# A change to a kernel

A Trainium2 kernel in raw Bass. Each change is traced through the code before it is run; then its result is given, and at the end why.

## The inputs

From the reference program:

~~~python
kernel_name = 'mk_gnn_resnorm_d1_gnn_r8_6d634c'
_drawn_inputs = setup_inputs
def setup_inputs(seed: int=0):
    np.random.seed(seed)
    _w = jnp.asarray
    def _rec_inputs():
        import jax
        import jax.numpy as jnp
        _gk = jax.random.key(seed)
        x = -0.000202 + 1 * jax.random.normal(jax.random.fold_in(_gk, 1), (12500, 64), jnp.float32)
        src = jax.random.randint(jax.random.fold_in(_gk, 2), (400000,), 0, 12500, jnp.int32)
        dst = jnp.minimum((12500 * jax.random.uniform(jax.random.fold_in(_gk, 3), (400000,)) ** 2.0).astype(jnp.int32), 99999)
        _o = jnp.argsort(dst, stable=True)
        src = src[_o]
        dst = dst[_o]
        edge_attr_64 = -8.47137e-05 + 0.99988 * jax.random.normal(jax.random.fold_in(_gk, 11), (400000, 64), jnp.float32)
        return (x, src, dst, edge_attr_64)
    x, src, dst, edge_attr_64 = _rec_inputs()
    def _L0_gnn_setup():
        import jax, jax.numpy as jnp
        import numpy as np
        D = 64
        N_ATOMS = 12500
        N_BONDS = 187500
        def _gated_mlp(x, W1, b1, W2, b2, G1, g1, G2, g2):
            h = jax.nn.silu(x @ W1 + b1)
            h = jax.nn.silu(h @ W2 + b2)
            g = jax.nn.silu(x @ G1 + g1)
            g = jax.nn.sigmoid(g @ G2 + g2)
            return h * g
        key = jax.random.key(seed)
        ks = jax.random.split(key, 8)
        s = 1.0 / np.sqrt(D)
        return {'atom_features': jax.random.normal(ks[0], (N_ATOMS, D), jnp.float32), 'bond_features': jax.random.normal(ks[1], (N_BONDS, D), jnp.float32), 'W1': jax.random.normal(ks[2], (D, D), jnp.float32) * s, 'b1': jnp.zeros((D,), jnp.float32), 'W2': jax.random.normal(ks[3], (D, D), jnp.float32) * s, 'b2': jnp.zeros((D,), jnp.float32), 'G1': jax.random.normal(ks[4], (D, D), jnp.float32) * s, 'g1': jnp.zeros((D,), jnp.float32), 'G2': jax.random.normal(ks[5], (D, D), jnp.float32) * s, 'g2': jnp.zeros((D,), jnp.float32), 'bond_atom_indices': jax.random.randint(ks[6], (N_BONDS, 2), 0, N_ATOMS, jnp.int32)}
    _L0_gnn_all = _L0_gnn_setup()
    _L0_gnn_in = {k: v for k, v in _L0_gnn_all.items() if k in ('W1', 'b1', 'W2', 'b2', 'G1', 'g1', 'G2', 'g2')}
    del _L0_gnn_all
    return {'x': x, 'src': src, 'dst': dst, 'edge_attr_64': edge_attr_64, 'L0_gnn_W1': _L0_gnn_in['W1'], 'L0_gnn_b1': _L0_gnn_in['b1'], 'L0_gnn_W2': _L0_gnn_in['W2'], 'L0_gnn_b2': _L0_gnn_in['b2'], 'L0_gnn_G1': _L0_gnn_in['G1'], 'L0_gnn_g1': _L0_gnn_in['g1'], 'L0_gnn_G2': _L0_gnn_in['G2'], 'L0_gnn_g2': _L0_gnn_in['g2']}
def setup_inputs(seed=0):
    import zlib
    import numpy as np
    out = dict(_drawn_inputs(seed))
    spreads = {'L0_gnn_b1': (0.0, 0.1),
     'L0_gnn_b2': (0.0, 0.1),
     'L0_gnn_g1': (0.0, 0.327),
     'L0_gnn_g2': (0.0, 0.1)}
    factors = {}
    for name, (base, spread) in spreads.items():
        noise = np.random.default_rng([zlib.crc32(name.encode()), seed]).standard_normal(out[name].shape)
        drawn = base * np.exp(spread * noise) if base else spread * noise
        out[name] = jnp.asarray(drawn.astype(out[name].dtype))
    for name, factor in factors.items():
        out[name] = (out[name] * factor).astype(out[name].dtype)
    return out
~~~

## The kernel

This version passes the check below.

~~~python
import numpy as np
import concourse.bass as bass
from concourse import mybir
from contextlib import ExitStack
P = 128
D = 64
NODES = 12500
EDGES = 400000
TILE = 128
TILES = 4
HALF = TILE * TILES
CHUNK = 2 * HALF
BODY = 4
CHUNKS = -(-EDGES // (CHUNK * BODY)) * BODY
HALVES = 2 * CHUNKS
WINDOW = 48
BLOCKS = -(-NODES // P)
NODES_PAD = BLOCKS * P
SUM_COLS = -(-NODES_PAD // WINDOW) * WINDOW
LEAD = 2
SLOTS = 4
ZEROS = SUM_COLS // 3, SUM_COLS * 2 // 3
WINDOWS = SUM_COLS // WINDOW
LAST_BASE = SUM_COLS - WINDOW
FINAL = 7
FINALS = BLOCKS // FINAL
DIRECT = 2
EPS = 1e-5
assert (FINAL + 1) * D <= HALF
assert FINALS * FINAL == BLOCKS and CHUNKS % BODY == 0 and CHUNKS <= HALF
assert BLOCKS == CHUNKS // BODY and FINALS % 2 == 0 and DIRECT == 2
def build(nc, x_nodes, x_edges, dst_firsts, dst_tiles, first_weights, second_weights, b_first, b_second, out):
    fp32, bf16, i32 = mybir.dt.float32, mybir.dt.bfloat16, mybir.dt.int32
    ALU, ACT, AX = mybir.AluOpType, mybir.ActivationFunctionType, mybir.AxisListType
    def exists(c):
        return not isinstance(c, int) or 0 <= c < CHUNKS
    def wait(eng, sem, value):
        if not isinstance(value, int) or value > 0:
            eng.wait_ge(sem, value)
    def pipeline(eng, step):
        for s in range(-LEAD, BODY):
            step(0, s)
        with eng.Fori(1, CHUNKS // BODY - 1) as j:
            for s in range(BODY):
                step(j, s)
        for s in range(BODY + LEAD):
            step(CHUNKS // BODY - 1, s)
    with ExitStack() as ctx:
        def sb(name, shape, dt=fp32):
            return ctx.enter_context(nc.sbuf_tensor(name, shape, dt))
        def ps(name, shape):
            return ctx.enter_context(nc.psum_tensor(name, shape, fp32))
        def sem(name):
            return ctx.enter_context(nc.semaphore(name))
        w1g1 = sb("w1g1", [P, P])
        w2g2 = sb("w2g2", [P, D])
        b1g1 = sb("b1g1", [P, 1])
        bias_two = sb("bias_two", [P, 2, D])
        warm_rows = sb("warm_rows", [P, P], bf16)
        iota = sb("iota", [P, WINDOW])
        fold = sb("fold", [P, D])
        x_in = [sb(f"x_in{s}", [P, HALF]) for s in range(SLOTS)]
        hidden = [sb(f"hidden{s}", [P, 2, HALF]) for s in range(2)]
        silu = [sb(f"silu{s}", [P, 2 * TILES, D]) for s in range(2)]
        gate = [sb(f"gate{s}", [P, 2 * TILES, D]) for s in range(2)]
        msg = [sb(f"msg{s}", [P, 2 * TILES, D]) for s in range(2)]
        onehot = [sb(f"onehot{s}", [P, 2 * TILES, WINDOW]) for s in range(2)]
        dst_t = sb("dst_t", [P, CHUNKS, 2 * TILES], i32)
        dst_first = sb("dst_first", [P, CHUNKS], i32)
        base = sb("base", [P, CHUNKS], i32)
        dst_starts = sb("dst_starts", [1, 2, CHUNKS], i32)
        starts = sb("starts", [1, 2, CHUNKS], i32)
        rel_ends = sb("rel_ends", [P, 2, CHUNKS])
        above = sb("above", [P, CHUNKS])
        outside = sb("outside", [P, HALF], bf16)
        chunk_outside = sb("chunk_outside", [1, CHUNKS], i32)
        most_outside = sb("most_outside", [1, 1], i32)
        rel = sb("rel", [P, CHUNKS, 2 * TILES], i32)
        target = sb("target", [P, 1, 2 * TILES])
        staged = [sb(f"staged{s}", [P, 2, WINDOW]) for s in range(BODY)]
        sums = sb("sums", [P, SUM_COLS])
        x_t = sb("x_t", [D, P])
        fours = sb("fours", [D, 1])
        y = sb("y", [P, BLOCKS, D])
        sq = [sb(f"sq{s}", [P, FINAL, D]) for s in range(2)]
        stat = sb("stat", [P, 3, BLOCKS])
        eps = sb("eps", [P, 1])
        warm = sb("warm", [1, 1])
        p_first = [ps(f"p_first{s}", [P, 2, HALF]) for s in range(2)]
        p_second = [ps(f"p_second{s}", [P, 2, 2 * TILES, D]) for s in range(2)]
        w1_in, w2_in, b1_in = sem("w1_in"), sem("w2_in"), sem("b1_in")
        x_loaded = [sem(f"x_loaded{s}") for s in range(SLOTS)]
        dst_t_in = sem("dst_t_in")
        firsts_in, starts_in, base_ready, starts_ready = sem("firsts_in"), sem("starts_in"), sem("base_ready"), sem("starts_ready")
        fours_ready, x_t_in, x_scaled, x_added = sem("fours_ready"), sem("x_t_in"), sem("x_scaled"), sem("x_added")
        eps_ready = sem("eps_ready")
        iota_ready, consts = sem("iota_ready"), sem("consts")
        warm_rows_ready = sem("warm_rows_ready")
        first_begun, second_begun, seg_begun = sem("first_begun"), sem("second_begun"), sem("seg_begun")
        sums_zero, sums_third_zero = sem("sums_zero"), sem("sums_third_zero")
        first_rel_ready, rel_ready, rel_ended = sem("first_rel_ready"), sem("rel_ready"), sem("rel_ended")
        outside_step, outside_counted = sem("outside_step"), sem("outside_counted")
        chunk_outside_ready, most_ready = sem("chunk_outside_ready"), sem("most_ready")
        first_done, hidden_ready = sem("first_done"), sem("hidden_ready")
        second_done, silu_ready, gate_ready = sem("second_done"), sem("silu_ready"), sem("gate_ready")
        onehot_ready, msg_ready = sem("onehot_ready"), sem("msg_ready")
        biased, act_biased = sem("biased"), sem("act_biased")
        bias_two_in, second_warm = sem("bias_two_in"), sem("second_warm")
        w_biased = sem("sweep_biased")
        seg_done, sums_staged, sums_added = sem("seg_done"), sem("sums_staged"), sem("sums_added")
        w_x, w_first = sem("sweep_x"), sem("sweep_first")
        w_hidden, w_second, w_silu, w_gate = sem("sweep_hidden"), sem("sweep_second"), sem("sweep_silu"), sem("sweep_gate")
        w_msg, w_half = sem("sweep_msg"), sem("sweep_half")
        w_target, w_onehot, w_seg, w_added = sem("sweep_target"), sem("sweep_onehot"), sem("sweep_seg"), sem("sweep_added")
        swept = sem("swept")
        fold_done, y_copied = sem("fold_done"), sem("y_copied")
        squared, summed, std_ready, rstd_ready = sem("squared"), sem("summed"), sem("std_ready"), sem("rstd_ready")
        normed, direct_normed = sem("normed"), sem("direct_normed")
        stored = sem("stored")
        def folded(f):
            banks = [p[:, o, :, :].rearrange("p t d -> p (t d)") for p in p_second for o in range(2)]
            banks += [p[:, o, :] for p in p_first for o in range(2)]
            return banks[f % 8][:, 0:FINAL * D]
        def is_direct(f):
            return f % DIRECT == 1
        def directs(f):
            return sum(is_direct(g) for g in range(f + 1))
        def copies(f):
            return f + 1 - directs(f)
        def sweep(eng, chunk_work, sems, before=None, after=None, settle=None, finish=None):
            eng.wait_ge(most_ready, 1)
            most = eng.value_load(most_outside[0:1, 0:1])
            def work():
                if before:
                    before()
                eng.wait_ge(chunk_outside_ready, 1)
                with eng.Fori(0, CHUNKS) as c:
                    wide = eng.value_load(chunk_outside[0:1, bass.ds(c, 1)])
                    with eng.If(wide > 0):
                        chunk_work(c)
                    with eng.Else():
                        settle(c) if settle else eng.drain()
                        for sem, by in sems:
                            eng.sem_inc(sem, by)
                if after:
                    after()
            if finish:
                with eng.If(most < 1):
                    finish()
                with eng.Else():
                    work()
                    finish()
            else:
                with eng.If(most > 0):
                    work()
        def norm(eng, f, source, normed):
            cols = slice(f * FINAL, (f + 1) * FINAL)
            eng.tensor_tensor(y[:, cols, :], source,
                              stat[:, 2, cols].rearrange("p (b o) -> p b o", o=1).broadcast_to([P, FINAL, D]),
                              ALU.mult).then_inc(normed, 1)
        block = ctx.enter_context(nc.Block())
        @block.sync
        def _(sp):
            def load_x(j, s):
                sp.dma_start(x_in[s][:, :], x_edges[:, bass.ds(j * SLOTS + s, 1), :].rearrange("p a n -> p (a n)"))\
                  .then_inc(x_loaded[s], 16)
            def load_dst_t(j):
                part = bass.ds(j * BODY, BODY)
                sp.dma_start(dst_t[:, part, :], dst_tiles[:, part, :]).then_inc(dst_t_in, 16)
            def load_nodes(b):
                sp.dma_start(x_t[:, :], x_nodes[:, bass.ds(b, 1), :].rearrange("d a n -> d (a n)")).then_inc(x_t_in, 16)
            load_x(0, 0)
            load_x(0, 1)
            load_dst_t(0)
            for h in range(2):
                sp.dma_start(dst_first[D * h:D * h + D, :], dst_firsts[h:h + 1].rearrange("o c -> (o c)")
                             .partition_broadcast(D)).then_inc(firsts_in, 16)
            sp.dma_start(dst_starts[:, :, :].rearrange("p h c -> p (h c)"), dst_firsts.rearrange("(o h) c -> o (h c)", o=1))\
              .then_inc(starts_in, 16)
            load_x(0, 2)
            load_x(0, 3)
            load_nodes(0)
            for j in range(1, 3):
                for s in range(SLOTS):
                    sp.wait_ge(first_done, (j - 1) * SLOTS + s + 1)
                    load_x(j, s)
                sp.wait_ge(first_rel_ready, 1)
                wait(sp, rel_ready, j - 1)
                load_dst_t(j)
                sp.wait_ge(x_added, j)
                load_nodes(j)
            with sp.Fori(3, CHUNKS // SLOTS - 1) as j:
                for s in range(SLOTS):
                    sp.wait_ge(first_done, j * SLOTS + (s + 1 - SLOTS))
                    load_x(j, s)
                sp.wait_ge(rel_ready, j - 1)
                load_dst_t(j)
                sp.wait_ge(x_added, j)
                load_nodes(j)
            for s in range(SLOTS):
                sp.wait_ge(first_done, CHUNKS - 2 * SLOTS + s + 1)
                load_x(CHUNKS // SLOTS - 1, s)
            sp.wait_ge(rel_ready, CHUNKS // BODY - 2)
            load_dst_t(CHUNKS // BODY - 1)
            sp.wait_ge(x_added, BLOCKS - 1)
            load_nodes(BLOCKS - 1)
            def chunk_work(c):
                sp.wait_ge(w_added, c * WINDOWS + 1)
                sp.dma_start(x_in[0][:, :], x_edges[:, bass.ds(c, 1), :].rearrange("p a n -> p (a n)"))\
                  .then_inc(w_x, 16)
            def before():
                sp.wait_ge(sums_added, HALVES)
                sp.sem_inc(w_x, 16)
            sweep(sp, chunk_work, [(w_x, 16)], before, settle=lambda c: sp.wait_ge(w_x, c * 16 + 16))
            for f in range(FINALS):
                if is_direct(f):
                    sp.wait_ge(direct_normed, directs(f))
                else:
                    sp.wait_ge(normed, copies(f))
                sp.dma_start(out[:, f * FINAL:(f + 1) * FINAL, :], y[:, f * FINAL:(f + 1) * FINAL, :])\
                  .then_inc(stored, 16)
            sp.wait_ge(stored, 16 * FINALS)
        @block.gpsimd
        def _(pool):
            pool.memset(warm_rows[:, :], 1.0).then_inc(warm_rows_ready, 1)
            pool.memset(fours[:, :], 4.0).then_inc(fours_ready, 1)
            pool.memset(eps[:, :], 4 * EPS).then_inc(eps_ready, 1)
            pool.iota(iota[:, :], [[1, WINDOW]], base=0, channel_multiplier=0,
                      allow_small_or_imprecise_dtypes=True).then_inc(iota_ready, 1)
            pool.memset(sums[:, ZEROS[0]:ZEROS[1]], 0.0).then_inc(sums_zero, 1)
            pool.wait_ge(starts_in, 16)
            pool.tensor_scalar(starts[:, :, :], dst_starts[:, :, :], 0.0, float(LAST_BASE), ALU.max, ALU.min)\
                .then_inc(starts_ready, 1)
            pool.memset(sums[:, ZEROS[1]:], 0.0).then_inc(sums_zero, 1)
            def window_starts(c):
                return nc.values_load_multi_w_load_instructions(
                    starts[0:1, :, bass.ds(c, 1)].rearrange("p h o -> p (h o)"), engines=[mybir.EngineType.Pool],
                    min_val=0, max_val=LAST_BASE,
                    skip_runtime_bounds_check_because="bases() clamps every start on the chip")[1]
            def add_nodes(b, added):
                pool.wait_ge(x_t_in, b * 16 + 16)
                pool.tensor_tensor(x_t[:, :], x_t[:, :], fours[:, :].broadcast_to([D, P]), ALU.mult).then_inc(x_scaled, 1)
                cols = bass.ds(b * P, P)
                pool.wait_ge(x_scaled, b + 1)
                wait(pool, sums_added, added)
                pool.tensor_tensor(sums[0:D, cols], sums[0:D, cols], x_t[:, :], ALU.add).then_inc(x_added, 1)
            def relative(j):
                chunks = bass.ds(j * BODY, BODY)
                pool.wait_ge(dst_t_in, j * 16 + 16)
                pool.tensor_tensor(rel[:, chunks, :], dst_t[:, chunks, :],
                                   base[:, chunks].rearrange("p (c o) -> p c o", o=1).broadcast_to([P, BODY, 2 * TILES]),
                                   ALU.subtract).then_inc(rel_ready, 1)
            def add(b, s):
                c = b * BODY + s
                if isinstance(b, int) and c == 0:
                    add_nodes(0, 0)
                at = window_starts(c)
                pool.wait_ge(sums_staged, c + 1)
                for h in range(2):
                    if s == 0 and h == 0:
                        pool.wait_ge(x_added, b + 1)
                    if s == 2 and h == 0 and not (isinstance(b, int) and b in (0, BLOCKS - 1)):
                        pool.wait_ge(x_added, b + 2)
                    wait(pool, sums_added, c * 2 + h)
                    pool.tensor_tensor(sums[:, bass.ds(at[h], WINDOW)], sums[:, bass.ds(at[h], WINDOW)],
                                       staged[s % BODY][:, h, :], ALU.add).then_inc(sums_added, 1)
                if s == 1 and not (isinstance(b, int) and b == BLOCKS - 1):
                    if isinstance(b, int) and b == 0:
                        pool.wait_ge(base_ready, 2)
                    relative(b + 1)
                if isinstance(b, int) and b == 0:
                    if s == 3:
                        add_nodes(1, 2 * BODY)
                elif s == 1 and not (isinstance(b, int) and b == BLOCKS - 1):
                    add_nodes(b + 1, b * (2 * BODY) + 4)
            pool.wait_ge(sums_zero, 2)
            pool.wait_ge(sums_third_zero, 1)
            pool.wait_ge(fours_ready, 1)
            pool.wait_ge(starts_ready, 1)
            for s in range(BODY):
                add(0, s)
            pool.memset(fold[:, :], -1 / D).then_inc(consts, 1)
            pool.wait_ge(consts, 1)
            for h in range(2):
                pool.affine_select(out=fold[:, :], in_=fold[:, :], compare_op=ALU.not_equal, fill=1 - 1 / D,
                                   base=-D * h, pattern=[[-1, D]], channel_multiplier=1).then_inc(consts, 1)
                pool.wait_ge(consts, 2 + h)
            with pool.Fori(1, CHUNKS // BODY - 1) as j:
                for s in range(BODY):
                    add(j, s)
            for s in range(BODY):
                add(BLOCKS - 1, s)
            for f in range(FINALS):
                if not is_direct(f):
                    pool.wait_ge(rstd_ready, f // 2 + 1)
                    pool.wait_ge(y_copied, copies(f))
                    norm(pool, f, y[:, f * FINAL:(f + 1) * FINAL, :], normed)
        @block.scalar
        def _(act):
            act.dma_start(w1g1[:, :], first_weights).then_inc(w1_in, 16)
            act.dma_start(b1g1[:, :], b_first).then_inc(b1_in, 16)
            act.dma_start(bias_two[:, :, :].rearrange("p k d -> p (k d)"), b_second.rearrange("k d -> (k d)")
                          .partition_broadcast(P)).then_inc(bias_two_in, 16)
            act.wait_ge(warm_rows_ready, 1)
            act.activation(warm[:, :], warm_rows[0:1, 0:1], ACT.Silu)
            act.dma_start(w2g2[:, :], second_weights).then_inc(w2_in, 16)
            def first(s, hidden_ready):
                act.activation(hidden[s % 2][:, :, :], p_first[s % 2][:, :, :], ACT.Silu, bias=b1g1[:, 0:1])\
                   .then_inc(hidden_ready, 1)
            def second(s, silu_ready, gate_ready):
                act.activation(silu[s % 2][:, :, :], p_second[s % 2][:, 0, :, :], ACT.Silu).then_inc(silu_ready, 1)
                act.activation(gate[s % 2][:, :, :], p_second[s % 2][:, 1, :, :], ACT.Tanh, scale=0.5).then_inc(gate_ready, 1)
            def step(j, s):
                c = j * BODY + s
                if exists(c):
                    act.wait_ge(second_done, c + 1)
                    wait(act, msg_ready, c - 1)
                    second(s, silu_ready, gate_ready)
                if exists(c - 1):
                    act.wait_ge(seg_done, c)
                    if not isinstance(c, int) or c >= BODY:
                        act.wait_ge(sums_added, c * 2 + 2 - 2 * BODY)
                    act.activation(staged[(s - 1) % BODY][:, :, :], p_first[(s - 1) % 2][:, :, 0:WINDOW], ACT.Copy)\
                       .then_inc(sums_staged, 1)
                if exists(c + 2):
                    if isinstance(j, int) and c == -2:
                        act.wait_ge(b1_in, 16)
                    act.wait_ge(first_done, c + 3)
                    first(s + 2, hidden_ready)
                if s == 3 and exists(c + 2):
                    if isinstance(j, int) and j == 0:
                        act.wait_ge(bias_two_in, 16)
                    act.wait_ge(silu_ready, c + 1)
                    act.activation(p_second[s % 2][:, 0, :, :], bias_two[:, 0, :].rearrange("p (k d) -> p k d", k=1)
                                   .broadcast_to([P, 2 * TILES, D]), ACT.Copy).then_inc(act_biased, 1)
            pipeline(act, step)
            def chunk_work(c):
                act.wait_ge(w_first, c + 1)
                first(0, w_hidden)
                act.wait_ge(w_second, c + 1)
                second(0, w_silu, w_gate)
            sweep(act, chunk_work, [(w_hidden, 1), (w_silu, 1), (w_gate, 1)])
            act.activation(warm[:, :], warm_rows[0:1, 0:1], ACT.Sqrt)
            act.wait_ge(eps_ready, 1)
            for f in range(FINALS + 1):
                if f < FINALS:
                    act.wait_ge(fold_done, f + 1)
                    if f >= 2:
                        act.wait_ge(summed, f - 1)
                    act.activation(sq[f % 2][:, :, :].rearrange("p b d -> p (b d)"), folded(f), ACT.Square, scale=0.125)\
                       .then_inc(squared, 1)
                    if not is_direct(f):
                        act.activation(y[:, f * FINAL:(f + 1) * FINAL, :].rearrange("p b d -> p (b d)"), folded(f), ACT.Copy)\
                           .then_inc(y_copied, 1)
                if f and f % 2 == 0:
                    cols = slice((f - 2) * FINAL, f * FINAL)
                    act.wait_ge(summed, f)
                    act.activation(stat[:, 1, cols], stat[:, 0, cols], ACT.Sqrt, bias=eps[:, 0:1]).then_inc(std_ready, 1)
        @block.vector
        def _(dve):
            def hot(s, relative, onehot_ready):
                dve.tensor_tensor(onehot[s % 2][:, :, :],
                                  iota[:, :].rearrange("p (o w) -> p o w", o=1).broadcast_to([P, 2 * TILES, WINDOW]),
                                  relative.rearrange("p h (i o) -> p (h i) o", o=1)
                                  .broadcast_to([P, 2 * TILES, WINDOW]),
                                  ALU.is_equal).then_inc(onehot_ready, 1)
            def message(s, msg_ready):
                dve.scalar_tensor_tensor(msg[s % 2][:, :, :], gate[s % 2][:, :, :], 1.0, silu[s % 2][:, :, :],
                                         ALU.add, ALU.mult).then_inc(msg_ready, 1)
            def preset(s, o, biased):
                dve.tensor_copy(p_second[s % 2][:, o, :, :], bias_two[:, o, :].rearrange("p (k d) -> p k d", k=1)
                                .broadcast_to([P, 2 * TILES, D])).then_inc(biased, 1)
            def gated(c, s):
                dve.wait_ge(silu_ready, c + 1)
                dve.wait_ge(gate_ready, c + 1)
                message(s, msg_ready)
            def step(j, s):
                c = j * BODY + s
                if isinstance(j, int) and c == -2:
                    dve.memset(sums[:, 0:ZEROS[0]], 0.0).then_inc(sums_third_zero, 1)
                    dve.wait_ge(firsts_in, 32)
                    bases(slice(0, BODY))
                    dve.wait_ge(bias_two_in, 16)
                    dve.wait_ge(second_warm, 1)
                    for k in range(2):
                        for o in range(2):
                            preset(k, o, biased)
                    dve.wait_ge(dst_t_in, 16)
                    dve.wait_ge(base_ready, 1)
                    relative_first()
                    dve.wait_ge(iota_ready, 1)
                if exists(c):
                    presets = exists(c + 2)
                    if presets and s != 3:
                        dve.wait_ge(silu_ready, c + 1)
                        preset(s, 0, biased)
                    gated(c, s)
                    if presets:
                        preset(s, 1, biased)
                if exists(c + 1):
                    if isinstance(j, int) and c == -1:
                        dve.wait_ge(first_rel_ready, 1)
                    if s == 3:
                        dve.wait_ge(rel_ready, j + 1)
                    wait(dve, seg_done, c)
                    hot(s + 1, rel[:, bass.ds(c + 1, 1), :], onehot_ready)
                if exists(c) and s == 0:
                    rel_extremes(j)
                if isinstance(j, int) and c == 1:
                    bases(slice(BODY, CHUNKS))
                if isinstance(j, int) and c == CHUNKS - 3:
                    flag_outside()
                if isinstance(j, int) and c == CHUNKS - 1:
                    most()
            def relative_first():
                dve.tensor_tensor(rel[:, 0:BODY, :], dst_t[:, 0:BODY, :],
                                  base[:, 0:BODY].rearrange("p (c o) -> p c o", o=1).broadcast_to([P, BODY, 2 * TILES]),
                                  ALU.subtract).then_inc(first_rel_ready, 1)
            def bases(part):
                dve.tensor_scalar(base[:, part], dst_first[:, part], 0.0, float(LAST_BASE), ALU.max, ALU.min)\
                   .then_inc(base_ready, 1)
            def rel_extremes(j):
                chunks = bass.ds(j * BODY, BODY)
                dve.tensor_reduce(rel_ends[:, 0, chunks], rel[:, chunks, :], AX.X, ALU.max).then_inc(rel_ended, 1)
                dve.tensor_reduce(rel_ends[:, 1, chunks], rel[:, chunks, :], AX.X, ALU.min).then_inc(rel_ended, 1)
            def flag_outside():
                dve.wait_ge(rel_ended, 2 * (CHUNKS // BODY))
                dve.tensor_scalar(above[:, :], rel_ends[:, 0, :], float(WINDOW - 1), None, ALU.is_gt)\
                   .then_inc(outside_step, 1)
                dve.wait_ge(outside_step, 1)
                dve.memset(outside[:, CHUNKS:], 0.0).then_inc(outside_step, 1)
                dve.scalar_tensor_tensor(outside[:, 0:CHUNKS], rel_ends[:, 1, :], 0.0, above[:, :], ALU.is_lt, ALU.add)\
                   .then_inc(outside_step, 1)
            def most():
                dve.wait_ge(outside_counted, 1)
                dve.tensor_copy(chunk_outside[:, :], p_second[0][0:1, 0, :, :].rearrange("p t d -> p (t d)")[:, 0:CHUNKS]).then_inc(chunk_outside_ready, 1)
                dve.tensor_reduce(most_outside[:, :], p_second[0][0:1, 0, :, :].rearrange("p t d -> p (t d)")[:, 0:CHUNKS], AX.X, ALU.max).then_inc(most_ready, 1)
            pipeline(dve, step)
            def chunk_work(c):
                chunk = bass.ds(c, 1)
                dve.wait_ge(w_target, c * (3 + WINDOWS) + 1)
                dve.tensor_scalar(target[:, :, :], rel[:, chunk, :], float(WINDOW), float(1 << 20),
                                  ALU.is_lt, ALU.mult).then_inc(w_target, 1)
                dve.wait_ge(w_target, c * (3 + WINDOWS) + 2)
                dve.scalar_tensor_tensor(target[:, :, :], rel[:, chunk, :], 0.0, target[:, :, :],
                                         ALU.is_ge, ALU.mult).then_inc(w_target, 1)
                dve.wait_ge(w_target, c * (3 + WINDOWS) + 3)
                dve.tensor_tensor(target[:, :, :], target[:, :, :], dst_t[:, chunk, :], ALU.add).then_inc(w_target, 1)
                dve.wait_ge(w_silu, c + 1)
                dve.wait_ge(w_gate, c + 1)
                for o in range(2):
                    preset(0, o, w_biased)
                message(0, w_msg)
                with dve.Fori(0, WINDOWS) as w:
                    n = c * WINDOWS + w
                    dve.wait_ge(w_target, c * (3 + WINDOWS) + w + 4)
                    hot(0, target[:, :, :], w_onehot)
                    dve.wait_ge(w_onehot, n + 1)
                    dve.tensor_scalar(target[:, :, :], target[:, :, :], float(WINDOW), None, ALU.subtract)\
                       .then_inc(w_target, 1)
                    dve.wait_ge(w_seg, n + 1)
                    window = bass.ds(w * WINDOW, WINDOW)
                    dve.tensor_tensor(sums[:, window], sums[:, window], p_first[1][:, 0, 0:WINDOW], ALU.add)\
                       .then_inc(w_half, 1)
                    dve.wait_ge(w_half, n + 1)
                    dve.tensor_tensor(sums[:, window], sums[:, window], p_first[1][:, 1, 0:WINDOW], ALU.add)\
                       .then_inc(w_added, 1)
            def before():
                dve.wait_ge(sums_added, HALVES)
                for o in range(2):
                    preset(0, o, w_biased)
                dve.sem_inc(w_added, 1)
                dve.sem_inc(w_target, 1)
            sweep(dve, chunk_work, [(w_target, 3 + WINDOWS), (w_biased, 2), (w_msg, 1), (w_onehot, WINDOWS),
                                    (w_half, WINDOWS), (w_added, WINDOWS)], before,
                  after=lambda: dve.drain().then_inc(swept, 1))
            def variance(f):
                cols = slice(f * FINAL, (f + 1) * FINAL)
                dve.wait_ge(squared, f + 1)
                dve.tensor_reduce(stat[:, 0, cols], sq[f % 2][:, :, :], AX.X, ALU.add).then_inc(summed, 1)
            def inverse(n):
                cols = slice(2 * n * FINAL, (2 * n + 2) * FINAL)
                dve.wait_ge(std_ready, n + 1)
                dve.reciprocal(stat[:, 2, cols], stat[:, 1, cols]).then_inc(rstd_ready, 1)
            def direct(f):
                dve.wait_ge(rstd_ready, f // 2 + 1)
                norm(dve, f, folded(f).rearrange("p (b d) -> p b d", d=D), direct_normed)
            for f in range(FINALS + 1):
                if f < FINALS:
                    variance(f)
                if f and f % 2 == 0:
                    inverse(f // 2 - 1)
                    direct(f - 1)
        @block.tensor
        def _(pe):
            def keep_warm(n):
                for _ in range(n):
                    pe.matmul(p_first[0][:, 0, :], warm_rows[:, :],
                              warm_rows[:, :].rearrange("p (o n) -> p o n", o=1).broadcast_to([P, TILES, P]),
                              start=True, stop=True, skip_group_check=True)
            pe.wait_ge(warm_rows_ready, 1)
            for n in range(4):
                warm = pe.matmul(p_second[n // 2][:, n % 2, :, :].rearrange("p t d -> p (t d)"), warm_rows[:, :],
                                 warm_rows[:, :].rearrange("p (o n) -> p o n", o=1).broadcast_to([P, TILES, P]),
                                 start=True, stop=True, skip_group_check=True)
            warm.then_inc(second_warm, 1)
            keep_warm(4)
            pe.wait_ge(w1_in, 16)
            def first(s, first_done):
                pe.sem_inc(first_begun, 1)
                for h in range(2):
                    rows = slice(D * h, D * h + D)
                    for o in range(2):
                        to = slice(D * o, D * o + D)
                        last = pe.matmul(p_first[s % 2][to, h, :], w1g1[rows, to], x_in[s % SLOTS][rows, :],
                                         start=True, stop=True)
                last.then_inc(first_done, 1)
            def second(s, second_done):
                pe.sem_inc(second_begun, 1)
                for t in range(2 * TILES):
                    edges = slice(t * D, t * D + D)
                    for o in range(2):
                        rows = slice(D * o, D * o + D)
                        for h in range(2):
                            last = pe.matmul(p_second[s % 2][D * h:D * h + D, o, t, :], hidden[s % 2][rows, h, edges],
                                             w2g2[rows, :], start=False, stop=True, skip_group_check=True)
                last.then_inc(second_done, 1)
            def segment(s, p_seg, seg_done):
                pe.sem_inc(seg_begun, 1)
                for t in range(2 * TILES):
                    to = slice(D * (t % 2), D * (t % 2) + D)
                    for h in range(2):
                        edges = slice(D * h, D * h + D)
                        last = pe.matmul(p_seg[to, h, 0:WINDOW], msg[s % 2][edges, t, :], onehot[s % 2][edges, t, :],
                                         start=(t < 2), stop=(t >= 2 * TILES - 2), skip_group_check=True)
                last.then_inc(seg_done, 1)
            def presets(j, s):
                j, s = j + s // BODY, s % BODY
                first = isinstance(j, int) and j == 0
                return j * (2 * BODY - 1) + 2 * (s + 1) + (1 if s == 0 and not first else 0)
            def begin():
                for c in range(4):
                    if c > 1:
                        if c == 2:
                            pe.wait_ge(w2_in, 16)
                        pe.wait_ge(hidden_ready, c - 1)
                        pe.wait_ge(biased, presets(0, c - 2))
                        second(c - 2, second_done)
                    pe.wait_ge(x_loaded[c], 16)
                    first(c, first_done)
            def sums_of(c, s):
                pe.wait_ge(onehot_ready, c + 1)
                pe.wait_ge(msg_ready, c + 1)
                if not isinstance(c, int) or c + 2 < CHUNKS:
                    pe.wait_ge(hidden_ready, c + 3)
                if isinstance(c, int) and c >= CHUNKS - 2:
                    pe.wait_ge(sums_staged, c - 1)
                segment(s, p_first[s % 2], seg_done)
            begin()
            with pe.Fori(0, CHUNKS // BODY - 1) as j:
                for s in range(BODY):
                    c = j * BODY + s
                    sums_of(c, s)
                    pe.wait_ge(biased, presets(j, s + 2))
                    if s == 3:
                        pe.wait_ge(act_biased, j + 1)
                    pe.wait_ge(gate_ready, c + 1)
                    second(s + 2, second_done)
                    pe.wait_ge(sums_staged, c + 1)
                    pe.wait_ge(x_loaded[s], j * 16 + 32)
                    first(s + 4, first_done)
            for s in range(BODY):
                c = CHUNKS - BODY + s
                if s == 3:
                    pe.wait_ge(gate_ready, CHUNKS - 1)
                    pe.wait_ge(outside_step, 3)
                    pe.matmul(p_second[0][:, 0, :, :].rearrange("p t d -> p (t d)"), warm_rows[:, :],
                              outside[:, :], start=True, stop=True, skip_group_check=True).then_inc(outside_counted, 1)
                sums_of(c, s)
                if s < 2:
                    pe.wait_ge(biased, presets(CHUNKS // BODY - 1, s + 2))
                    pe.wait_ge(gate_ready, c + 1)
                    second(s + 2, second_done)
            def chunk_work(c):
                pe.wait_ge(w_x, c * 16 + 32)
                first(0, w_first)
                pe.wait_ge(w_hidden, c + 1)
                pe.wait_ge(w_biased, c * 2 + 2)
                second(0, w_second)
                with pe.Fori(0, WINDOWS) as w:
                    n = c * WINDOWS + w
                    pe.wait_ge(w_msg, c + 1)
                    pe.wait_ge(w_onehot, n + 1)
                    pe.wait_ge(w_added, n + 1)
                    segment(0, p_first[1], w_seg)
            def finish():
                pe.wait_ge(chunk_outside_ready, 1)
                pe.wait_ge(sums_staged, CHUNKS)
                keep_warm(2)
                pe.wait_ge(consts, 3)
                pe.wait_ge(sums_added, HALVES)
                pe.wait_ge(x_added, BLOCKS)
                for f in range(FINALS):
                    if f >= 8:
                        pe.wait_ge(squared, f - 7)
                        if is_direct(f - 8):
                            pe.wait_ge(direct_normed, directs(f - 8))
                        else:
                            pe.wait_ge(y_copied, copies(f - 8))
                    for b in range(FINAL):
                        n = f * FINAL + b
                        for o in range(2):
                            nodes = slice(n * P + o * D, n * P + (o + 1) * D)
                            last = pe.matmul(folded(f)[o * D:(o + 1) * D, b * D:(b + 1) * D], sums[:, nodes], fold[:, :],
                                             start=True, stop=True, skip_group_check=True)
                    last.then_inc(fold_done, 1)
            sweep(pe, chunk_work, [(w_first, 1), (w_second, 1), (w_seg, WINDOWS)],
                  before=lambda: pe.wait_ge(sums_added, HALVES),
                  after=lambda: pe.wait_ge(swept, 1), finish=finish)
def kernel(x, src, dst, edge_attr_64, L0_gnn_W1, L0_gnn_b1, L0_gnn_W2, L0_gnn_b2,
           L0_gnn_G1, L0_gnn_g1, L0_gnn_G2, L0_gnn_g2):
    import concourse.bacc as bacc
    from concourse.bass_utils import run_bass_kernel_spmd
    f32 = np.float32
    e = np.zeros((CHUNKS * CHUNK, D), f32)
    e[:EDGES] = np.asarray(edge_attr_64)
    d = np.full((CHUNKS * CHUNK,), NODES, np.int32)
    d[:EDGES] = np.asarray(dst)
    n = np.zeros((NODES_PAD, D), f32)
    n[:NODES] = np.asarray(x)
    w1g1 = np.concatenate([np.asarray(L0_gnn_W1), np.asarray(L0_gnn_G1)], 1)
    w2g2 = np.concatenate([np.asarray(L0_gnn_W2), np.asarray(L0_gnn_G2)], 0)
    arrays = {
        "x_nodes": n.T.reshape(D, BLOCKS, P),
        "x_edges": e.reshape(CHUNKS, 2, HALF, D).transpose(1, 3, 0, 2).reshape(P, CHUNKS, HALF),
        "dst_firsts": d.reshape(CHUNKS, 2, HALF)[:, :, 0].T,
        "dst_tiles": d.reshape(CHUNKS, 2, 2 * TILES, D).transpose(1, 3, 0, 2).reshape(P, CHUNKS, 2 * TILES),
        "w_first": np.concatenate([w1g1, w1g1], 0),
        "w_second": w2g2,
        "b_first": np.concatenate([np.asarray(L0_gnn_b1), np.asarray(L0_gnn_g1)]).reshape(P, 1),
        "b_second": np.stack([np.asarray(L0_gnn_b2), np.asarray(L0_gnn_g2)], 0),
    }
    arrays = {k: np.ascontiguousarray(v) for k, v in arrays.items()}
    nc = bacc.Bacc("TRN2", target_bir_lowering=False, num_devices=1)
    args = [nc.dram_tensor(k, v.shape, mybir.dt.from_np(v.dtype), kind="ExternalInput").ap()
            for k, v in arrays.items()]
    out = nc.dram_tensor("out", (P, BLOCKS, D), mybir.dt.float32, kind="ExternalOutput").ap()
    build(nc, *args, out)
    r = run_bass_kernel_spmd(nc, [arrays], core_ids=[0])
    return np.ascontiguousarray(r.results[0]["out"].transpose(1, 0, 2).reshape(NODES_PAD, D)[:NODES])
~~~

## The check

Each version is built for the chip and then run in the instruction-level simulator with its race detector on. The run must end, and the outputs must be finite and agree with the reference within bounds. A version can fail by a data race, a semaphore race, a deadlock, NaN or inf, wrong values, a read of memory that it has not written, or a refusal by the build. The simulator fills memory that was never written with NaN and refuses most reads of bytes that still belong to an earlier tile.

## Change 1, to the kernel above

~~~diff
--- before.py
+++ after.py
@@ -18,7 +18,8 @@
 NODES_PAD = BLOCKS * P
 SUM_COLS = -(-NODES_PAD // WINDOW) * WINDOW
 LEAD = 2
-SLOTS = 4
+TURN = 2
+SLOTS = 2 * TURN
 ZEROS = SUM_COLS // 3, SUM_COLS * 2 // 3
 WINDOWS = SUM_COLS // WINDOW
 LAST_BASE = SUM_COLS - WINDOW
@@ -104,7 +105,7 @@
         first_done, hidden_ready = sem("first_done"), sem("hidden_ready")
         second_done, silu_ready, gate_ready = sem("second_done"), sem("silu_ready"), sem("gate_ready")
         onehot_ready, msg_ready = sem("onehot_ready"), sem("msg_ready")
-        biased, act_biased = sem("biased"), sem("act_biased")
+        biased, odd_biased = sem("biased"), sem("odd_biased")
         bias_two_in, second_warm = sem("bias_two_in"), sem("second_warm")
         w_biased = sem("sweep_biased")
         seg_done, sums_staged, sums_added = sem("seg_done"), sem("sums_staged"), sem("sums_added")
@@ -162,8 +163,9 @@
         @block.sync
         def _(sp):
             def load_x(j, s):
-                sp.dma_start(x_in[s][:, :], x_edges[:, bass.ds(j * SLOTS + s, 1), :].rearrange("p a n -> p (a n)"))\
-                  .then_inc(x_loaded[s], 16)
+                slot = TURN + s if isinstance(j, int) and j == 0 and s < TURN else s % TURN
+                sp.dma_start(x_in[slot][:, :], x_edges[:, bass.ds(j * BODY + s, 1), :].rearrange("p a n -> p (a n)"))\
+                  .then_inc(x_loaded[slot], 16)
             def load_dst_t(j):
                 part = bass.ds(j * BODY, BODY)
                 sp.dma_start(dst_t[:, part, :], dst_tiles[:, part, :]).then_inc(dst_t_in, 16)
@@ -181,29 +183,32 @@
             load_x(0, 3)
             load_nodes(0)
             for j in range(1, 3):
-                for s in range(SLOTS):
-                    sp.wait_ge(first_done, (j - 1) * SLOTS + s + 1)
+                for s in range(BODY):
+                    sp.wait_ge(first_done, j * BODY + s + 1 - TURN)
                     load_x(j, s)
-                sp.wait_ge(first_rel_ready, 1)
-                wait(sp, rel_ready, j - 1)
-                load_dst_t(j)
-                sp.wait_ge(x_added, j)
-                load_nodes(j)
-            with sp.Fori(3, CHUNKS // SLOTS - 1) as j:
-                for s in range(SLOTS):
-                    sp.wait_ge(first_done, j * SLOTS + (s + 1 - SLOTS))
+                    if s == 1:
+                        sp.wait_ge(first_rel_ready, 1)
+                        wait(sp, rel_ready, j - 1)
+                        load_dst_t(j)
+                        sp.wait_ge(x_added, j)
+                        load_nodes(j)
+            with sp.Fori(3, CHUNKS // BODY - 1) as j:
+                for s in range(BODY):
+                    sp.wait_ge(first_done, j * BODY + (s + 1 - TURN))
                     load_x(j, s)
-                sp.wait_ge(rel_ready, j - 1)
-                load_dst_t(j)
-                sp.wait_ge(x_added, j)
-                load_nodes(j)
-            for s in range(SLOTS):
-                sp.wait_ge(first_done, CHUNKS - 2 * SLOTS + s + 1)
-                load_x(CHUNKS // SLOTS - 1, s)
-            sp.wait_ge(rel_ready, CHUNKS // BODY - 2)
-            load_dst_t(CHUNKS // BODY - 1)
-            sp.wait_ge(x_added, BLOCKS - 1)
-            load_nodes(BLOCKS - 1)
+                    if s == 1:
+                        sp.wait_ge(rel_ready, j - 1)
+                        load_dst_t(j)
+                        sp.wait_ge(x_added, j)
+                        load_nodes(j)
+            for s in range(BODY):
+                sp.wait_ge(first_done, CHUNKS - BODY + s + 1 - TURN)
+                load_x(CHUNKS // BODY - 1, s)
+                if s == 1:
+                    sp.wait_ge(rel_ready, CHUNKS // BODY - 2)
+                    load_dst_t(CHUNKS // BODY - 1)
+                    sp.wait_ge(x_added, BLOCKS - 1)
+                    load_nodes(BLOCKS - 1)
             def chunk_work(c):
                 sp.wait_ge(w_added, c * WINDOWS + 1)
                 sp.dma_start(x_in[0][:, :], x_edges[:, bass.ds(c, 1), :].rearrange("p a n -> p (a n)"))\
@@ -332,7 +337,7 @@
                         act.wait_ge(bias_two_in, 16)
                     act.wait_ge(silu_ready, c + 1)
                     act.activation(p_second[s % 2][:, 0, :, :], bias_two[:, 0, :].rearrange("p (k d) -> p k d", k=1)
-                                   .broadcast_to([P, 2 * TILES, D]), ACT.Copy).then_inc(act_biased, 1)
+                                   .broadcast_to([P, 2 * TILES, D]), ACT.Copy).then_inc(odd_biased, 1)
             pipeline(act, step)
             def chunk_work(c):
                 act.wait_ge(w_first, c + 1)
@@ -384,7 +389,7 @@
                     dve.wait_ge(second_warm, 1)
                     for k in range(2):
                         for o in range(2):
-                            preset(k, o, biased)
+                            preset(k, o, odd_biased if k and not o else biased)
                     dve.wait_ge(dst_t_in, 16)
                     dve.wait_ge(base_ready, 1)
                     relative_first()
@@ -393,7 +398,7 @@
                     presets = exists(c + 2)
                     if presets and s != 3:
                         dve.wait_ge(silu_ready, c + 1)
-                        preset(s, 0, biased)
+                        preset(s, 0, odd_biased if s % 2 else biased)
                     gated(c, s)
                     if presets:
                         preset(s, 1, biased)
@@ -506,13 +511,13 @@
             warm.then_inc(second_warm, 1)
             keep_warm(4)
             pe.wait_ge(w1_in, 16)
-            def first(s, first_done):
+            def first(s, x, first_done):
                 pe.sem_inc(first_begun, 1)
                 for h in range(2):
                     rows = slice(D * h, D * h + D)
                     for o in range(2):
                         to = slice(D * o, D * o + D)
-                        last = pe.matmul(p_first[s % 2][to, h, :], w1g1[rows, to], x_in[s % SLOTS][rows, :],
+                        last = pe.matmul(p_first[s % 2][to, h, :], w1g1[rows, to], x_in[x][rows, :],
                                          start=True, stop=True)
                 last.then_inc(first_done, 1)
             def second(s, second_done):
@@ -534,20 +539,21 @@
                         last = pe.matmul(p_seg[to, h, 0:WINDOW], msg[s % 2][edges, t, :], onehot[s % 2][edges, t, :],
                                          start=(t < 2), stop=(t >= 2 * TILES - 2), skip_group_check=True)
                 last.then_inc(seg_done, 1)
-            def presets(j, s):
-                j, s = j + s // BODY, s % BODY
-                first = isinstance(j, int) and j == 0
-                return j * (2 * BODY - 1) + 2 * (s + 1) + (1 if s == 0 and not first else 0)
+            def set_bias(j, s):
+                pe.wait_ge(biased, j * 3 + 2 + s)
+                if s:
+                    pe.wait_ge(odd_biased, j + 1)
             def begin():
                 for c in range(4):
                     if c > 1:
                         if c == 2:
                             pe.wait_ge(w2_in, 16)
                         pe.wait_ge(hidden_ready, c - 1)
-                        pe.wait_ge(biased, presets(0, c - 2))
+                        set_bias(0, c - 2)
                         second(c - 2, second_done)
-                    pe.wait_ge(x_loaded[c], 16)
-                    first(c, first_done)
+                    x = TURN + c if c < TURN else c % TURN
+                    pe.wait_ge(x_loaded[x], 16)
+                    first(c, x, first_done)
             def sums_of(c, s):
                 pe.wait_ge(onehot_ready, c + 1)
                 pe.wait_ge(msg_ready, c + 1)
@@ -557,18 +563,16 @@
                     pe.wait_ge(sums_staged, c - 1)
                 segment(s, p_first[s % 2], seg_done)
             begin()
-            with pe.Fori(0, CHUNKS // BODY - 1) as j:
-                for s in range(BODY):
-                    c = j * BODY + s
+            with pe.Fori(0, (CHUNKS - BODY) // TURN) as j:
+                for s in range(TURN):
+                    c = j * TURN + s
                     sums_of(c, s)
-                    pe.wait_ge(biased, presets(j, s + 2))
-                    if s == 3:
-                        pe.wait_ge(act_biased, j + 1)
+                    set_bias(j + 1, s)
                     pe.wait_ge(gate_ready, c + 1)
-                    second(s + 2, second_done)
+                    second(s, second_done)
                     pe.wait_ge(sums_staged, c + 1)
                     pe.wait_ge(x_loaded[s], j * 16 + 32)
-                    first(s + 4, first_done)
+                    first(s, s, first_done)
             for s in range(BODY):
                 c = CHUNKS - BODY + s
                 if s == 3:
@@ -578,12 +582,12 @@
                               outside[:, :], start=True, stop=True, skip_group_check=True).then_inc(outside_counted, 1)
                 sums_of(c, s)
                 if s < 2:
-                    pe.wait_ge(biased, presets(CHUNKS // BODY - 1, s + 2))
+                    set_bias(CHUNKS // TURN - 1, s)
                     pe.wait_ge(gate_ready, c + 1)
                     second(s + 2, second_done)
             def chunk_work(c):
                 pe.wait_ge(w_x, c * 16 + 32)
-                first(0, w_first)
+                first(0, 0, w_first)
                 pe.wait_ge(w_hidden, c + 1)
                 pe.wait_ge(w_biased, c * 2 + 2)
                 second(0, w_second)
~~~

### Trace

1. The diff, hunk by hunk.
 - Constants: `TURN = 2`, and `SLOTS = 2 * TURN` is still 4.
 - Semaphores: `act_biased` becomes `odd_biased`; the count is unchanged.
 - `load_x`: slot choice for `x_in` and `x_loaded`; chunk index now `j * BODY + s`.
 - Sync loops: `first_done` thresholds change; `load_dst_t` and `load_nodes` move to after s == 1.
 - Scalar: the s == 3 bias copy increments `odd_biased`.
 - Vector: odd presets of half o = 0 increment `odd_biased`, both initially and in the loop.
 - Tensor: `first` takes slot `x`; `presets` becomes `set_bias`; `begin` is adapted; the main loop runs two chunks per trip; the tail and the sweep call are adapted.

2. Sizes. 400000 / 4096 rounds up to 98, so CHUNKS = 392; 12500 / 128 rounds up to 98, so BLOCKS = 98. `assert BLOCKS == CHUNKS // BODY` holds. No tensor grows.

3. Slots on the writing side. Chunks 0 and 1 go to slots 2 and 3, since j is the integer 0 and s < 2. Chunks 2 and 3 go to slots 0 and 1. Every later chunk goes to slot c % 2, because BODY is even. On the reading side, `begin` uses `x = TURN + c if c < TURN else c % TURN`, giving 2, 3, 0, 1. In the loop, `first(s, s, first_done)` handles chunk 2j + s + 4 from slot s. The two sides agree.

4. Can a reader pass before its chunk lands? `x_loaded[0]` receives 16 for chunk 2 and 16 each for 4, 6 and so on. Trip j = 0, s = 0 handles chunk 4 and waits for 32. Trip j = 100 handles chunk 204, the 102nd load of that slot, and waits 1632 = 102 * 16. The last trip, j = (392 - 4) / 2 - 1 = 193, handles chunk 390 and waits 3120; chunks 2, 4, ..., 390 are 195 loads, 3120. Slots 2 and 3 are each waited for once, at 16. The counts match.

5. Can a load overwrite a slot still being read, or can two loads in flight share a semaphore? Chunk 4 waits `first_done` at 4 + 0 + 1 - 2 = 3, so chunk 2 has been read. Chunk 200 waits 199, so chunk 198 is done; the last, chunk 391, waits 390, so chunk 389 is done. Before that `first_done`, tensor had waited for the earlier load's full count. The Trainium skill's DMA page says two transfers in flight on one semaphore can fill each other's count; here the earlier load has always been consumed first, which settles this.

6. Does the shallower ring with the inner waits form a cycle? Sync now holds chunks 4j + 2 onward behind `rel_ready` j - 1 and `x_added` j.
 - j = 1: `first_rel_ready` comes from vector's prologue, which needs no edge chunk; `x_added` 1 comes from `add_nodes(0, 0)` before chunk 0 is added.
 - j = 2: chunk 10 waits on `x_added` 2, which follows chunk 3's addition. `first(7)` already waits `sums_staged` 4, and chunks through 7 need none of the held loads. The add also needs `x_t_in` 32, issued at j = 1, and `relative(1)` needs `dst_t_in` 32, also issued at j = 1. `base_ready` 2 comes at vector c == 1.
 - j = 50: chunk 202 waits on `rel_ready` 49 and `x_added` 50, both made in pool's `add(48, 1)`, chunk 193. Their loads were issued at block 49. Nothing there needs chunk 202.
 - j = 97: `rel_ready` 96 and `x_added` 97 come from `add(95, 1)`, chunk 381.
 No cycle appears.

7. Do the moved index and node loads come late for pool or vector? Block j's loads formerly followed a wait of `first_done` (j - 1) * 4 + 4 = 4j. Now s == 1 waits 4j + 1 + 1 - 2 = 4j. `x_t` is still overwritten only after `x_added` j, and `dst_t` block j is a fresh region. `dst_t_in` stays ordered: block 1 follows `first_rel_ready`, block 2 follows `rel_ready` 1. Same protection as the consumers need.

8. Bias counts. Initially vector gives `biased` 3 increments (chunk 0 both halves, chunk 1 half o = 1) and `odd_biased` 1. Each later even chunk gives `biased` 2; each odd chunk gives `biased` 1, and `odd_biased` 1 from vector at s == 1 or scalar at s == 3. `set_bias(j, s)` for chunk 2j + s waits 3j + 2 + s. Chunk 0: 2. Chunk 1: 3 and odd 1. Chunk 2: 5. Chunk 3: 6 and odd 2. Chunk 5: 9 and odd 3. Chunk 391 (j = 195): 588 and odd 196; totals are 196 * 3 = 588 and 196. In the loop `set_bias(j + 1, s)` is for chunk c + 2 = 2(j + 1) + s. Exact.

9. `odd_biased` now has two producing engines. Can scalar's increment stand in for vector's? Vector's second increment serves chunk 3, and tensor waits 2 before `second` of chunk 3. Scalar's increment at c = 3 follows `act.wait_ge(second_done, c + 1)`, value 4, which is chunk 3's completion and hence after tensor's wait of 2. Vector's next, at c = 5, follows `silu_ready` 6, hence `second_done` 6, hence tensor's wait of `odd_biased` 3. Scalar at c = 7 follows `second_done` 8, after the wait of 4. Each increment follows the wait on the previous value; the two engines are chained at every handover, including 387 and 389. Vector's first two increments are likewise separated, since the second follows `silu_ready` 2. No ambiguity remains.

10. `p_second` hazards. The vector preset of o = 0 follows `silu_ready`, that of o = 1 follows `gated`, and tensor retains the `gate_ready` wait. The skill's PSUM page makes two engines in one bank and quadrant a collision; o = 0 and o = 1 occupy separate 2 KiB banks (8 * 64 fp32), and each bank's preset precedes the matmuls through the waits in step 8.

11. Tensor loop parity. `second(s, ...)` uses `hidden[s]` and `p_second[s]` for chunk c + 2, same parity. Trips cover c = 0..387, the tail 388..391, with `second` for 390 and 391 at s = 0, 1. `first` writes `p_first[s]` after `sums_staged` c + 1, with `hidden_ready` c + 3 already waited in `sums_of`.

12. Leftover names. `act_biased` and `presets` in tensor have no remaining user; vector's local `presets` boolean is separate. The sweep's `first(0, 0, w_first)` reads `x_in[0]`, filled under `w_x` after `sums_added` reaches HALVES.

13. Weighing: no fault was met. The riskiest new access is the shared `odd_biased`, closed by `act.wait_ge(second_done, c + 1)` and `dve.wait_ge(silu_ready, c + 1)`; next is slot reuse, closed by the `+ 1 - TURN` waits. The forecast is a pass.

Verdict before the run: it passes the check (chance of passing: 91 in 100).

### Result

The version passed the check. It also gave the right result on a Trainium2 chip.

## Why change 1 passed

A near version failed with a data race:

~~~text
RaceCondition: Single-core race (core 0)
READ(x_in0) without proper synchronization with prior op WRITE(x_in0) that updates x_loaded0 to 32, but this READ only waited on x_loaded0 >= 16. The prior op is SDMA packets on HWDGE queue of SP (qSPDynamicHW) engines 0,1,2,3,4,5,6,7,8,9,10,11,12,13,14,15 (#9 on engine 0).
Prior Instruction I-62 :  SP DMACopy wait:S[first_done]>=3 out=[dt.float32@x_in0_set:[[512, 128], [1, 512]]] in=[dt.float32@x_edges_set+2048:[[200704, 128], [1, 512]]] queue=qSPDynamicHW mode=Copy oob_is_err=True cce_op=AluOpType.bypass single_packet=False ant_dge_precooked=True  update:S[x_loaded0]+=16
[cut]
~~~

From that version to this one:

~~~diff
--- before.py
+++ after.py
@@ -572,5 +572,5 @@
                     second(s, second_done)
                     pe.wait_ge(sums_staged, c + 1)
-                    pe.wait_ge(x_loaded[s], j * 16 + 16)
+                    pe.wait_ge(x_loaded[s], j * 16 + 32)
                     first(s, s, first_done)
             for s in range(BODY):
~~~

The easiest place to break is the wait in tensor's main loop before it reads `x_in[s]`. `load_x` puts chunks 2 and 3 in slots 0 and 1, and `begin` consumes them after `x_loaded` reaches 16. The loop's first trip reads chunk 4 from slot 0, which is the second load counted by `x_loaded[0]`, so its own completion is at 32. `pe.wait_ge(x_loaded[s], j * 16 + 32)` asks for exactly that. In the last trip, j = 193, it asks for 3120, which is 195 loads.

The near version had `j * 16 + 16` there. Its message names the pair. I-62 waits `first_done` >= 3 and reads `x_edges_set+2048`, which is chunk 4 (4 * 512). It writes `x_in0` and brings `x_loaded0` to 32, while the read waited only for 16, a value chunk 2's load had already supplied.

On the writing side, chunk 4's load waits `first_done` 3, so chunk 2 has been read before its slot is refilled.

The rule comes from the message, and the Trainium skill's DMA page agrees: a read ordered only by the load's semaphore must wait for the full count of the load that supplies its bytes. The simulator passed this version, and a separate chip run gave the right result.

The trace in hindsight. The forecast was right. Step 4 decided it: it counts the loads per slot (32 for chunk 4, 1632 for chunk 204, 3120 for chunk 390) and matches them to the wait, the very value the near version had wrong. Step 5 closes the refill side and the shared-semaphore doubt. Step 13 ranks the shared `odd_biased` as riskier than slot reuse and names only the `+ 1 - TURN` waits for the latter; the message shows that the `+ 32` wait of step 4 carries the read side. The passing run leaves no race or cycle reported for the doubts of steps 6 and 9. No step rested on left-out lines.

To carry over. When a prologue's loads are moved onto slots that a loop reuses, recount each slot's semaphore from its first load and check that the loop's first and last waits name the load whose bytes they read.
